# A change to a kernel

A Trainium2 kernel in Tile for eight cores. Each change is traced through the code before it is run; then its result is given, and at the end why.

## The inputs

From the reference program:

~~~python
kernel_name = 'mk_perceiver_d1_seqx_r4_47a45c'
~~~

The reference program's inputs, by name, type and shape, before any split over the cores:

~~~text
x: bfloat16 [16, 64, 256]
ctx_1024: bfloat16 [16, 256, 256]
L0_xattn_Wq: bfloat16 [256, 256]
L0_xattn_bq: bfloat16 [256]
L0_xattn_Wk: bfloat16 [256, 256]
L0_xattn_bk: bfloat16 [256]
L0_xattn_Wv: bfloat16 [256, 256]
L0_xattn_bv: bfloat16 [256]
L0_xattn_Wo: bfloat16 [256, 256]
L0_xattn_bo: bfloat16 [256]
L0_attn_W_qkv: bfloat16 [768, 256]
L0_attn_b_qkv: bfloat16 [768]
L0_attn_W_lat: bfloat16 [16, 16]
L0_attn_b_lat: bfloat16 [16]
L0_attn_W_proj: bfloat16 [256, 256]
L0_attn_b_proj: bfloat16 [256]
L0_ffn_router_w: bfloat16 [256, 8]
L0_ffn_router_b: bfloat16 [8]
L0_ffn_expert_up: bfloat16 [8, 1024, 256]
L0_ffn_expert_down: bfloat16 [8, 256, 1024]
~~~

## The kernel

This version passes the check below.

~~~python
import numpy as np
import ml_dtypes
import concourse.bass as bass
import concourse.tile as tile
from concourse import mybir
BF = mybir.dt.bfloat16
F32 = mybir.dt.float32
ACT = mybir.ActivationFunctionType
ALU = mybir.AluOpType
AX = mybir.AxisListType
NK = 256.0
EPS = 1e-5
NP = 3
MS, MA = 36.57, 0.4286
def input_shard_spec():
    ax = ("core_a", "core_b", "hbm")
    return {"x": (ax, None, None), "ctx_1024": (ax, None, None)}
def _window_counts():
    s, w = 64, 7
    half = w // 2
    cnt = np.zeros((s, s), np.float64)
    for i in range(s):
        a, b = max(0, i - half), min(s, i + half + 1)
        for k in range(a, b):
            cnt[i, k] += 1
        pad = w - (b - a)
        if pad > 0:
            cnt[i, s - 1 if a == 0 else 0] += pad
    return cnt
def _consts():
    bf = ml_dtypes.bfloat16
    p = np.arange(128)
    parts = {}
    parts["ident"] = np.eye(128)
    e = np.zeros((128, 2, 128))
    for c in range(2):
        e[p % 32 == c, c, :] = -1.0
    parts["E"] = e.reshape(128, 256)
    e2 = np.zeros((128, 2, 2, 64))
    for b in range(2):
        for c in range(2):
            e2[p % 32 == 16 * b + 2 * c, b, c, :] = -1.0
    parts["E2"] = e2.reshape(128, 256)
    q = np.arange(64)
    isel = np.zeros((2, 64, 2, 64))
    isel[:, q, :, q] = 1.0
    parts["isel"] = isel.reshape(128, 128)
    cnt = _window_counts()
    lm = np.where(cnt > 0, np.log(np.maximum(cnt, 1)), -30000.0)
    hi = lm.astype(bf).astype(np.float64)
    lo = np.where(cnt > 0, lm - hi, 0.0)
    parts["lm"] = np.tile(np.concatenate([hi, lo], 0), (1, 2))
    parts["bm"] = (p[:, None] // 16 == np.arange(8)[None, :]).astype(np.float64)
    off, cols, o = {}, [], 0
    for k, v in parts.items():
        off[k] = o
        o += v.shape[1]
        cols.append(v)
    off["ident"] = 0
    cb = np.concatenate(cols, 1).astype(np.float32).astype(bf)
    cf = np.zeros((128, 4), np.float32)
    cf[:, 0] = np.where((p // 16) % 2 == 0, 0.25, 0.0)
    cf[:, 1] = np.where((p // 16) % 2 == 1, 0.25, 0.0)
    return cb, off, cf
def kernel(tc, ins, outs):
    nc = tc.nc
    v, a, pe, gp = nc.vector, nc.scalar, nc.tensor, nc.gpsimd
    out = outs[0]
    cb_np, off, cf_np = _consts()
    cb_d = nc.inline_tensor(cb_np, name="cb_const")
    cf_d = nc.inline_tensor(cf_np, name="cf_const")
    with tc.sbuf_pool(name="w", bufs=1) as wp, tc.sbuf_pool(name="t", bufs=2) as tp, \
            tc.psum_pool(name="big", bufs=5) as bigp, tc.psum_pool(name="sm", bufs=2) as smp, \
            tc.psum_pool(name="res", bufs=1) as resp:
        def big(shape, dt=F32):
            return bigp.tile(shape, dt, tag="big", name="big")
        def sm(shape, dt=F32):
            return smp.tile(shape, dt, tag="sm", name="sm")
        x_sb = wp.tile([128, 256], BF, name="x_sb")
        nc.sync.dma_start(out=x_sb[:], in_=ins["x"].rearrange("b s d -> (b s) d"))
        ctxT = wp.tile([128, 2, 512], BF, name="ctxT")
        nc.sync.dma_start_transpose(out=ctxT[:], in_=ins["ctx_1024"].rearrange("b s d -> (b s) d"))
        def loadw(name, key, eng, n=2):
            t = wp.tile([128, n, 256], BF, name=name)
            src = ins[key] if key else ins["ctx_1024"].rearrange("b s d -> (b s) d")
            eng.dma_start(out=t[:], in_=src.rearrange("(c p) d -> p c d", p=128))
            return t
        cb = wp.tile([128, cb_np.shape[1]], BF, name="cb")
        cf = wp.tile([128, 4], F32, name="cf")
        bqr = wp.tile([1, 256], BF, name="bqr")
        nc.scalar.dma_start(out=cb[:, 0:128], in_=cb_d[:, 0:128])
        wq = loadw("wq", "L0_xattn_Wq", nc.scalar)
        wk = loadw("wk", "L0_xattn_Wk", nc.scalar)
        nc.sync.dma_start(out=cf[:], in_=cf_d[:, :])
        nc.sync.dma_start(out=bqr[:], in_=ins["L0_xattn_bq"][:].unsqueeze(0))
        ctxn = loadw("ctxn", None, nc.sync, 4)
        wv = loadw("wv", "L0_xattn_Wv", nc.sync)
        wqkv = loadw("wqkv", "L0_attn_W_qkv", nc.sync, 6)
        nc.sync.dma_start(out=cb[:, 128:], in_=cb_d[:, 128:])
        wo = wp.tile([128, 2, 256], BF, name="wo")
        for r in range(2):
            nc.sync.dma_start(out=wo[:, r, :], in_=ins["L0_xattn_Wo"].rearrange("(x r d) n -> r x d n", r=2, d=16)[r])
        ones = wp.tile([128, 256], BF, name="ones")
        v.memset(ones[:], 1.0)
        rows = wp.tile([128, 10, 256], BF, name="rows")
        v.memset(rows[:], 0.0)
        mhalf = wp.tile([128, 1], F32, name="mhalf")
        v.memset(mhalf[:], -0.5)
        ecst = wp.tile([128, 8], F32, name="ecst")
        v.memset(ecst[:], float(np.e))
        nkc = wp.tile([128, 1], BF, name="nkc")
        v.memset(nkc[:], -1.0 / NK)
        warm = wp.tile([128, 1], F32, name="warm")
        warm2 = wp.tile([128, 1], F32, name="warm2")
        gp.tensor_tensor(out=warm2[:], in0=ecst[:, 0:1], in1=mhalf[:], op=ALU.pow)
        def spin(ps, n):
            w = ps.shape[-1]
            for _ in range(n):
                pe.matmul(ps, lhsT=ones[:, 0:128], rhs=ones[:, 0:w], start=True, stop=True)
        wprojT = wp.tile([128, 2, 256], BF, name="wprojT")
        nc.sync.dma_start_transpose(out=wprojT[:], in_=ins["L0_attn_W_proj"][:, :])
        upT, dnT = [], []
        for e in range(8):
            u = wp.tile([128, 2, 1024], BF, name=f"up{e}")
            nc.sync.dma_start_transpose(out=u[:], in_=ins["L0_ffn_expert_up"][e])
            d = wp.tile([128, 8, 256], BF, name=f"dn{e}")
            nc.sync.dma_start_transpose(out=d[:], in_=ins["L0_ffn_expert_down"][e])
            upT.append(u)
            dnT.append(d)
        ident = cb[:, off["ident"]:off["ident"] + 128]
        E = cb[:, off["E"]:off["E"] + 256].rearrange("p (c k) -> p c k", c=2)
        E2 = cb[:, off["E2"]:off["E2"] + 256].rearrange("p (b c k) -> p b c k", b=2, c=2)
        isel = cb[:, off["isel"]:off["isel"] + 128]
        lm = cb[:, off["lm"]:off["lm"] + 128]
        bm = cb[:, off["bm"]:off["bm"] + 8]
        def layernorm(src, name):
            st = tp.tile([128, 6], F32, tag="st", name="st")
            v.bn_stats(out=st[:], in_=src)
            mv = tp.tile([128, 2], F32, tag="mv", name="mv")
            v.bn_aggr(out=mv[:], in_=st[:])
            ve = tp.tile([128, 1], F32, tag="ve", name="ve")
            v.tensor_scalar(out=ve[:], in0=mv[:, 1:2], scalar1=EPS, scalar2=None, op0=ALU.add)
            rs = tp.tile([128, 1], F32, tag="rs", name="rs")
            gp.tensor_tensor(out=rs[:], in0=ve[:], in1=mhalf[:], op=ALU.pow)
            xh = tp.tile([128, 256], BF, tag="xh", name="xh")
            v.tensor_scalar(out=xh[:], in0=src, scalar1=mv[:, 0:1], scalar2=rs[:], op0=ALU.subtract, op1=ALU.mult)
            ps = sm([128, 2, 128], BF)
            for c in range(2):
                pe.transpose(ps[:, c, :], xh[:, c * 128:(c + 1) * 128], ident)
            xT = wp.tile([128, 2, 128], BF, name=name)
            v.tensor_copy(out=xT[:], in_=ps[:])
            return xT
        order = tc.manual_schedule(engines={mybir.EngineType.PE, mybir.EngineType.Activation, mybir.EngineType.DVE, mybir.EngineType.Pool})
        order.__enter__()
        a.activation(warm[:], ones[:, 0:1], ACT.Relu)
        def wait_warm(n):
            idle = resp.tile([128, 512], F32, tag="res", name="res")
            spin(idle[:, 0:256], n)
        wait_warm(14)
        xT1 = layernorm(x_sb[:], "xT1")
        R = {k: i for i, k in enumerate(["bl", "bv", "bo", "aq", "ak", "av", "bp", "kl", "vl", "rb"])}
        gp.dma_start(out=rows[0:1, R["bv"], :], in_=ins["L0_xattn_bv"][:].unsqueeze(0))
        gp.dma_start(out=rows[0:1, R["aq"]:R["aq"] + 3, :], in_=ins["L0_attn_b_qkv"][:].rearrange("(a c d) -> a c d", a=1, c=3))
        gp.dma_start(out=rows[0:1, R["bl"], 0:128].rearrange("p (h d) -> p h d", d=16), in_=ins["L0_attn_b_lat"][:].unsqueeze(0).unsqueeze(0).to_broadcast([1, 8, 16]))
        wl = wp.tile([128, 16], BF, name="wl")
        gp.dma_start(out=wl[:], in_=ins["L0_attn_W_lat"][:, :].unsqueeze(0).to_broadcast([8, 16, 16]))
        for k, key in (("bo", "L0_xattn_bo"), ("bp", "L0_attn_b_proj")):
            gp.dma_start(out=rows[0:1, R[k], :], in_=ins[key][:].unsqueeze(0))
        gp.dma_start(out=rows[0:1, R["rb"], 0:8], in_=ins["L0_ffn_router_b"][:].unsqueeze(0))
        rw = wp.tile([128, 2, 8], BF, name="rw")
        gp.dma_start(out=rw[:], in_=ins["L0_ffn_router_w"].rearrange("(c p) e -> p c e", p=128))
        def row(k):
            return rows[:, R[k], :]
        def q_project(xT, wt, bias, name):
            ps = sm([128, 2, 128])
            for c in range(2):
                for kc in range(2):
                    pe.matmul(ps[:, c, :], lhsT=wt(kc, c), rhs=xT[:, kc, :], start=kc == 0, stop=False)
                pe.matmul(ps[:, c, :], lhsT=bias[:, c * 128:(c + 1) * 128], rhs=ones[0:bias.shape[0], 0:128], start=False, stop=True)
            q = wp.tile([128, 2, 2, 2, 64], BF, name=name)
            src = ps[:].rearrange("p c (b q) -> p c b q", b=2)
            v.tensor_scalar(out=q[:, :, :, 0, :], in0=src, scalar1=cf[:, 0:1], scalar2=None, op0=ALU.mult)
            a.activation(q[:, :, :, 1, :], src, ACT.Copy, scale=cf[:, 1:2])
            return q
        q1 = q_project(xT1, lambda kc, c: wq[:, kc, c * 128:(c + 1) * 128], bqr[:], "q1")
        kps = []
        for c in range(2):
            kps.append(big([128, 512]))
            for kc in range(2):
                pe.matmul(kps[c][:], lhsT=wk[:, kc, c * 128:(c + 1) * 128], rhs=ctxT[:, kc, :], start=kc == 0, stop=kc == 1)
        cs_ps = sm([128, 2, 2])
        for b in range(2):
            for c in range(2):
                for t in range(2):
                    pe.matmul(cs_ps[:, c, b:b + 1], lhsT=ctxn[:, b * 2 + t, c * 128:(c + 1) * 128], rhs=nkc[:], start=t == 0, stop=t == 1)
        csb = tp.tile([128, 2, 2], BF, name="csb")
        v.tensor_copy(out=csb[:], in_=cs_ps[:])
        wait_warm(1)
        mk_ps = sm([128, 2, 2])
        for c in range(2):
            for kc in range(2):
                pe.matmul(mk_ps[:, c, :], lhsT=wk[:, kc, c * 128:(c + 1) * 128], rhs=csb[:, kc, :], start=kc == 0, stop=kc == 1)
        mk = tp.tile([128, 2, 2], F32, name="mk")
        v.tensor_copy(out=mk[:], in_=mk_ps[:])
        kT = wp.tile([128, 2, 512], BF, name="kT")
        a.activation(kT[:, 0, 0:256], kps[0][:, 0:256], ACT.Identity, bias=mk[:, 0, 0:1])
        v.tensor_scalar(out=kT[:, 1, 0:256], in0=kps[1][:, 0:256], scalar1=mk[:, 1, 0:1], scalar2=None, op0=ALU.add)
        a.activation(kT[:, 0, 256:512], kps[0][:, 256:512], ACT.Identity, bias=mk[:, 0, 1:2])
        a.activation(kT[:, 1, 256:512], kps[1][:, 256:512], ACT.Identity, bias=mk[:, 1, 1:2])
        wait_warm(2)
        thl = [wp.tile([128, 4, 32], BF, name=f"thl{b}") for b in range(2)]
        low = [wp.tile([128, 4, 2], F32, name=f"low{b}") for b in range(2)]
        for b in range(2):
            gp.memset(thl[b][:], 0.0)
        def tau(b):
            return thl[b][:, :, 0:2]
        def small(tag):
            return tp.tile([128, 4, 2], F32, tag=tag, name=tag)
        mx = [wp.tile([128, 4, 2], F32, name=f"mx{b}") for b in range(2)]
        def plain_scores(b, g):
            ps = big([128, 2, 256])
            sl = slice(32 * g, 32 * g + 32)
            for c in range(2):
                pe.matmul(ps[:, c, :], lhsT=q1[sl, c, b, :, :], rhs=kT[sl, c, b * 256:(b + 1) * 256], start=True, stop=True,
                          tile_position=(32 * g, 0))
            return ps
        def row_max(b, g, ps):
            v.tensor_reduce(out=mx[b][:, g, :], in_=ps[:], axis=AX.X, op=ALU.max)
        def first_tau(b):
            dn, nu = small("dn"), small("nu")
            yield v.tensor_scalar(out=dn[:], in0=mx[b][:], scalar1=MS, scalar2=4.0, op0=ALU.mult, op1=ALU.add)
            v.scalar_tensor_tensor(out=nu[:], in0=mx[b][:], scalar=1.0 / MS, in1=mx[b][:], op0=ALU.subtract, op1=ALU.mult)
            yield v.reciprocal(out=dn[:], in_=dn[:])
            v.tensor_scalar(out=low[b][:], in0=mx[b][:], scalar1=-1.0, scalar2=-1.0 / NK, op0=ALU.add, op1=ALU.max)
            yield v.scalar_tensor_tensor(out=nu[:], in0=nu[:], scalar=MA * MS, in1=dn[:], op0=ALU.mult, op1=ALU.mult)
            yield v.tensor_tensor(out=tau(b), in0=nu[:], in1=low[b][:], op=ALU.max)
        tauT = [None, None]
        def tau_rows(b):
            ps = resp.tile([128, 128], BF, tag="res", name="res")
            pe.transpose(ps[:], thl[b][:].rearrange("p g r -> p (g r)"), ident)
            return ps
        def spread_rows(b, ps):
            tauT[b] = tp.tile([128, 128], BF, tag=f"tauT{b}", name="tauT")
            v.tensor_copy(out=tauT[b][:], in_=ps[:])
        def spread_tau(b):
            spread_rows(b, tau_rows(b))
        def scores(b):
            pss = [big([128, 2, 2, 128]) for g in range(4)]
            for c in range(2):
                for kc in range(2):
                    k0 = b * 256 + kc * 128
                    for g in range(4):
                        sl = slice(32 * g, 32 * g + 32)
                        pe.matmul(pss[g][:, c, kc, :], lhsT=kT[sl, c, k0:k0 + 128], rhs=q1[sl, c, b, :, :], start=True, stop=False, tile_position=(32 * g, 0))
                    for g in range(4):
                        sl = slice(32 * g, 32 * g + 32)
                        pe.matmul(pss[g][:, c, kc, :], lhsT=E[sl, c, :], rhs=tauT[b][sl, :], start=False, stop=True, tile_position=(32 * g, 0))
            return pss
        def kept(b, g, ps, on_dve=False):
            pt = tp.tile([128, 2, 2, 128], BF, tag=f"pt{b}{g}", name="pt")
            if on_dve:
                v.tensor_scalar(out=pt[:], in0=ps[:], scalar1=0.0, scalar2=None, op0=ALU.max)
            else:
                a.activation(pt[:], ps[:], ACT.Relu)
            return pt
        def support(b, g, pt):
            ct = tp.tile([128, 2, 2, 128], BF, tag=f"ct{b}{g}", name="ct")
            v.tensor_scalar(out=ct[:], in0=pt[:], scalar1=0.0, scalar2=None, op0=ALU.is_gt)
            return ct
        def sums(g, fs, pts):
            for i in range(2):
                for c in range(2):
                    for kc in range(2):
                        pe.matmul(fs[:, i, g, c:c + 1], lhsT=pts[i][:, c, kc, :], rhs=ones[:, 0:1], start=kc == 0, stop=kc == 1)
        def newton(b, fs, p):
            cn, w_, l_, lw = small("cn"), small("w_"), small("l_"), small("lw")
            yield v.reciprocal(out=cn[:], in_=fs[:, 1])
            yield v.scalar_tensor_tensor(out=w_[:], in0=fs[:, 0], scalar=1.0, in1=cn[:], op0=ALU.subtract, op1=ALU.mult)
            yield v.scalar_tensor_tensor(out=w_[:], in0=w_[:], scalar=1.4 if p == 0 else 1.0, in1=tau(b), op0=ALU.mult, op1=ALU.add)
            v.tensor_scalar(out=l_[:], in0=tau(b), scalar1=1.0 / NK, scalar2=None, op0=ALU.add)
            yield v.tensor_tensor(out=tau(b), in0=w_[:], in1=low[b][:], op=ALU.max)
            if p < NP - 2:
                v.scalar_tensor_tensor(out=lw[:], in0=fs[:, 0], scalar=1.0, in1=l_[:], op0=ALU.is_ge, op1=ALU.mult)
                yield v.scalar_tensor_tensor(out=low[b][:], in0=lw[:], scalar=-1.0 / NK, in1=low[b][:], op0=ALU.add, op1=ALU.max)
        v17 = wp.tile([128, 4, 16, 17], BF, name="v17")
        gp.memset(v17[:], 1.0)
        def values(b):
            ps = big([128, 2, 256])
            for t in range(2):
                for kc in range(2):
                    pe.matmul(ps[:, t, :], lhsT=ctxT[:, kc, (b * 2 + t) * 128:(b * 2 + t + 1) * 128], rhs=wv[:, kc, :], start=kc == 0, stop=False)
                pe.matmul(ps[:, t, :], lhsT=ones[:, 0:128], rhs=row("bv"), start=False, stop=True)
            for t in range(2):
                a.copy(out=v17[:, b * 2 + t, :, 0:16], in_=ps[:, t].rearrange("p (h d) -> p h d", d=16))
        wlx = tp.tile([128, 8, 16], BF, name="wlx")
        gp.tensor_tensor(out=wlx[:], in0=wl[:].unsqueeze(1).to_broadcast([128, 8, 16]), in1=bm.unsqueeze(2).to_broadcast([128, 8, 16]), op=ALU.mult)
        bd = wp.tile([128, 128], BF, name="bd")
        wT = wp.tile([128, 2, 768], BF, name="wT")
        def lat_blocks():
            bd_ps = sm([128, 128], BF)
            pe.transpose(bd_ps[:], wlx[:].rearrange("p h j -> p (h j)"), ident)
            a.copy(out=bd[:], in_=bd_ps[:])
        def fold(kc, j0, nj):
            ps = big([128, nj, 128])
            for j in range(nj):
                pe.matmul(ps[:, j, :], lhsT=wqkv[:, j0 + j, kc * 128:(kc + 1) * 128], rhs=ident if j0 + j < 2 else bd[:], start=True, stop=True)
            a.copy(out=wT[:, kc, j0 * 128:(j0 + nj) * 128], in_=ps[:].rearrange("p j d -> p (j d)"))
        def fold_bias():
            col_ps = sm([128, 4])
            for i in range(4):
                src = row("ak" if i < 2 else "av")
                pe.matmul(col_ps[:, i:i + 1], lhsT=src[:, (i % 2) * 128:(i % 2 + 1) * 128], rhs=ones[:, 0:1], start=True, stop=True)
            col = tp.tile([128, 4], BF, name="col")
            a.copy(out=col[:], in_=col_ps[:])
            brow_ps = sm([1, 4, 128])
            for i in range(4):
                pe.matmul(brow_ps[0:1, i, :], lhsT=col[:, i:i + 1], rhs=bd[:], start=True, stop=False)
                pe.matmul(brow_ps[0:1, i, :], lhsT=ones[:, 0:1], rhs=row("bl")[:, 0:128], start=False, stop=True)
            a.copy(out=rows[0:1, R["kl"]:R["kl"] + 2, :].rearrange("p a d -> p (a d)"), in_=brow_ps[:].rearrange("p i d -> p (i d)"))
        ps0 = [plain_scores(0, g) for g in range(3)]
        row_max(0, 0, ps0[0])
        values(0)
        row_max(0, 1, ps0[1])
        ps0.append(plain_scores(0, 3))
        row_max(0, 2, ps0[2])
        wait_warm(4)
        ps1 = [plain_scores(1, 0)]
        row_max(0, 3, ps0[3])
        values(1)
        wait_warm(3)
        t0 = first_tau(0)
        next(t0)
        row_max(1, 0, ps1[0])
        ps1 += [plain_scores(1, 1), plain_scores(1, 2), plain_scores(1, 3)]
        next(t0)
        lat_blocks()
        row_max(1, 1, ps1[1])
        next(t0)
        next(t0)
        fold(0, 0, 4)
        fold(1, 0, 4)
        wait_warm(4)
        row_max(1, 2, ps1[2])
        spread_tau(0)
        row_max(1, 3, ps1[3])
        t1 = first_tau(1)
        next(t1)
        wait_warm(2)
        pss = scores(0)
        for _ in t1:
            pass
        fold(0, 4, 2)
        fold(1, 4, 2)
        fold_bias()
        halves = [(p, b) for p in range(NP) for b in range(2)]
        pv = {}
        def values_of(b, g, pts):
            for i in range(2):
                for c in range(2):
                    for r in range(2):
                        for kc in range(2):
                            pe.matmul(pv[b][64 * r:64 * r + 64, i, c * 4 + g, :], lhsT=pts[i][:, c, kc, 64 * r:64 * r + 64],
                                      rhs=v17[:, b * 2 + kc, 8 * c + 2 * g + r, :], start=kc == 0, stop=kc == 1, tile_position=(0, 64 * r))
        oT = wp.tile([128, 2, 2, 64], BF, name="oT")
        def cross_out(b):
            o = pv[b]
            cn = tp.tile([128, 8], F32, tag="ocn", name="ocn")
            v.reciprocal(out=cn[:], in_=o[:, 1, :, 16])
            d_ = tp.tile([128, 8], F32, tag="od", name="od")
            v.scalar_tensor_tensor(out=d_[:], in0=o[:, 0, :, 16], scalar=1.0, in1=cn[:], op0=ALU.subtract, op1=ALU.mult)
            t_ = tp.tile([128, 8, 16], F32, tag="ot", name="ot")
            v.tensor_tensor(out=t_[:], in0=o[:, 1, :, 0:16], in1=d_[:].unsqueeze(2).to_broadcast([128, 8, 16]), op=ALU.mult)
            o1 = tp.tile([128, 128], BF, tag="o1", name="o1")
            v.tensor_tensor(out=o1[:].rearrange("p (x d) -> p x d", d=16), in0=o[:, 0, :, 0:16], in1=t_[:], op=ALU.subtract)
            ps = resp.tile([128, 128], BF, tag="res", name="res") if b == 0 else sm([128, 128], BF)
            pe.transpose(ps[:], o1[:], ident)
            a.copy(out=oT[:, :, b, :], in_=ps[:].rearrange("p (r q) -> p r q", r=2))
        def steps(gen, n=1):
            for _ in range(n):
                next(gen, None)
        res = None
        if True:
            upd = None
            for i, (p, b) in enumerate(halves):
                last = p == NP - 1
                nxt = halves[i + 1][1] if i + 1 < len(halves) else None
                if last:
                    full = sm([128, 512])
                    pv[b] = full[:, 0:272].rearrange("p (i x d) -> p i x d", i=2, x=8)
                else:
                    full = sm([128, 512])
                    fs = full[:, 0:16].rearrange("p (i g c) -> p i g c", i=2, g=4)
                if nxt is not None:
                    spin(full[:, 272:512], 9 if i < 2 else 6)
                add = (lambda g, pts: values_of(b, g, pts)) if last else (lambda g, pts: sums(g, fs, pts))
                pt, ct = [None] * 4, [None] * 4
                up = upd if upd is not None else iter(())
                pt[0] = kept(b, 0, pss[0])
                steps(up, 2)
                ct[0] = support(b, 0, pt[0])
                steps(up, 1)
                pt[1] = kept(b, 1, pss[1])
                ct[1] = support(b, 1, pt[1])
                steps(up, 1)
                add(0, (pt[0], ct[0]))
                pt[2] = kept(b, 2, pss[2])
                old = pss
                if nxt is not None and i > 0:
                    tauT_ps = tau_rows(nxt)
                add(1, (pt[1], ct[1]))
                ct[2] = support(b, 2, pt[2])
                if nxt is not None:
                    if i == 0:
                        tauT_ps = tau_rows(nxt)
                    spread_rows(nxt, tauT_ps)
                    pss = scores(nxt)
                add(2, (pt[2], ct[2]))
                pt[3] = kept(b, 3, old[3], on_dve=nxt is None)
                ct[3] = support(b, 3, pt[3])
                steps(up, 9)
                if nxt is None:
                    cross_out(0)
                    res = resp.tile([128, 256], F32, tag="res", name="res")
                    pe.matmul(res[:], lhsT=ident, rhs=x_sb[:], start=True, stop=False)
                    pe.matmul(res[:], lhsT=ones[:, 0:128], rhs=row("bo"), start=False, stop=False)
                add(3, (pt[3], ct[3]))
                upd = None if last else newton(b, fs, p)
            cross_out(1)
            for r in range(2):
                pe.matmul(res[:], lhsT=oT[:, r].rearrange("p b q -> p (b q)"), rhs=wo[:, r, :], start=False, stop=r == 1)
        order.__exit__(None, None, None)
        ml = wp.tile([128, 4, 32], BF, name="ml")
        gp.memset(ml[:], 0.0)
        nat = []
        for g in range(4):
            ps = big([128, 2, 2, 64])
            pe.matmul(ps[:].rearrange("p b c k -> p (b c) k"), lhsT=isel, rhs=lm[:, 0:64].unsqueeze(1).to_broadcast([128, 4, 64]), start=True, stop=True)
            nat.append(ps)
        xT2 = layernorm(res[:], "xT2")
        q2 = q_project(xT2, lambda kc, c: wT[:, kc, c * 128:(c + 1) * 128], row("aq"), "q2")
        kl_ps = sm([128, 2, 128])
        for c in range(2):
            for kc in range(2):
                pe.matmul(kl_ps[:, c, :], lhsT=wT[:, kc, 256 + c * 128:256 + (c + 1) * 128], rhs=xT2[:, kc, :], start=kc == 0, stop=False)
            pe.matmul(kl_ps[:, c, :], lhsT=row("kl")[:, c * 128:(c + 1) * 128], rhs=ones[:, 0:128], start=False, stop=True)
        klT = wp.tile([128, 2, 128], BF, name="klT")
        v.tensor_copy(out=klT[:], in_=kl_ps[:])
        vl_ps = sm([128, 256])
        for kc in range(2):
            pe.matmul(vl_ps[:], lhsT=xT2[:, kc, :], rhs=wT[:, kc, 512:768], start=kc == 0, stop=False)
        pe.matmul(vl_ps[:], lhsT=ones[:, 0:128], rhs=row("vl"), start=False, stop=True)
        vl = wp.tile([128, 16, 17], BF, name="vl")
        gp.memset(vl[:], 1.0)
        a.copy(out=vl[:, :, 0:16], in_=vl_ps[:].rearrange("p (h d) -> p h d", d=16))
        for g in range(4):
            sl = slice(32 * g, 32 * g + 32)
            ps = nat[g]
            for b in range(2):
                for c in range(2):
                    pe.matmul(ps[:, b, c, :], lhsT=q2[sl, c, b, :, :], rhs=klT[sl, c, b * 64:(b + 1) * 64], start=False, stop=True, tile_position=(32 * g, 0), skip_group_check=True)
            v.tensor_reduce(out=ml[:, g, :].rearrange("p (b r) -> p b r", b=2)[:, :, 0:4].rearrange("p b (c h) -> p b c h", h=2)[:, :, :, 0], in_=ps[:], axis=AX.X, op=ALU.max)
        ml_ps = sm([128, 128], BF)
        pe.transpose(ml_ps[:], ml[:].rearrange("p g r -> p (g r)"), ident)
        mT = tp.tile([128, 128], BF, name="mT")
        v.tensor_copy(out=mT[:], in_=ml_ps[:])
        P2 = wp.tile([128, 4, 2, 128], BF, name="P2")
        tra = []
        for g in range(4):
            ps = big([128, 2, 128])
            pe.matmul(ps[:], lhsT=lm, rhs=isel.unsqueeze(1).to_broadcast([128, 2, 128]), start=True, stop=True)
            tra.append(ps)
        for g in range(4):
            sl = slice(32 * g, 32 * g + 32)
            ps = tra[g]
            for b in range(2):
                pp = slice(64 * b, 64 * b + 64)
                tpos = (32 * g, 64 * b)
                for c in range(2):
                    pe.matmul(ps[pp, c, :], lhsT=klT[sl, c, b * 64:(b + 1) * 64], rhs=q2[sl, c, b, :, :], start=False, stop=False, tile_position=tpos, skip_group_check=True)
                    pe.matmul(ps[pp, c, :], lhsT=E2[sl, b, c, :], rhs=mT[sl, :], start=False, stop=True, tile_position=tpos, skip_group_check=True)
            a.activation(P2[:, g], ps[:], ACT.Exp)
        gl = tp.tile([128, 1], BF, name="gl")
        a.activation(gl[:], P2[:, 3, 1, 127:128], ACT.Gelu)
        o2_ps = sm([128, 16, 17])
        for b in range(2):
            pp = slice(64 * b, 64 * b + 64)
            for h in range(16):
                c, g, r = h // 8, (h % 8) // 2, h % 2
                pe.matmul(o2_ps[pp, h, :], lhsT=P2[pp, g, c, r * 64:(r + 1) * 64], rhs=vl[pp, h, :], start=True, stop=True, tile_position=(64 * b, 64 * b))
        rd = tp.tile([128, 16], F32, name="rd")
        v.reciprocal(out=rd[:], in_=o2_ps[:, :, 16])
        o2 = tp.tile([128, 16, 16], BF, name="o2")
        v.tensor_tensor(out=o2[:], in0=o2_ps[:, :, 0:16], in1=rd[:].unsqueeze(2).to_broadcast([128, 16, 16]), op=ALU.mult)
        o2T_ps = sm([128, 2, 128], BF)
        for c in range(2):
            pe.transpose(o2T_ps[:, c, :], o2[:].rearrange("p h d -> p (h d)")[:, c * 128:(c + 1) * 128], ident)
        o2T = wp.tile([128, 2, 128], BF, name="o2T")
        v.tensor_copy(out=o2T[:], in_=o2T_ps[:])
        pe.matmul(res[:], lhsT=ones[:, 0:128], rhs=row("bp"), start=False, stop=False, skip_group_check=True)
        for c in range(2):
            pe.matmul(res[:], lhsT=o2T[:, c, :], rhs=wprojT[:, c, :], start=False, stop=c == 1, skip_group_check=True)
        xT3 = layernorm(res[:], "xT3")
        acc = wp.tile([128, 256], F32, name="acc")
        a.copy(out=acc[:], in_=res[:])
        lg_ps = sm([128, 8])
        for c in range(2):
            pe.matmul(lg_ps[:], lhsT=xT3[:, c, :], rhs=rw[:, c, :], start=c == 0, stop=False)
        pe.matmul(lg_ps[:], lhsT=ones[:, 0:128], rhs=row("rb")[:, 0:8], start=False, stop=True)
        lg = tp.tile([128, 8], F32, name="lg")
        v.tensor_copy(out=lg[:], in_=lg_ps[:])
        m8 = tp.tile([128, 8], F32, name="m8")
        v.max(out=m8[:], in_=lg[:])
        df = tp.tile([128, 8], F32, name="df")
        v.tensor_scalar(out=df[:], in0=lg[:], scalar1=m8[:, 0:1], scalar2=None, op0=ALU.subtract)
        ex = tp.tile([128, 8], F32, name="ex")
        gp.tensor_tensor(out=ex[:], in0=ecst[:], in1=df[:], op=ALU.pow)
        se = tp.tile([128, 1], F32, name="se")
        v.tensor_reduce(out=se[:], in_=ex[:], axis=AX.X, op=ALU.add)
        v.reciprocal(out=se[:], in_=se[:])
        comb = wp.tile([128, 8], F32, name="comb")
        v.scalar_tensor_tensor(out=comb[:], in0=lg[:], scalar=m8[:, 1:2], in1=ex[:], op0=ALU.is_ge, op1=ALU.mult)
        v.tensor_scalar(out=comb[:], in0=comb[:], scalar1=se[:], scalar2=None, op0=ALU.mult)
        obf = wp.tile([128, 256], BF, name="obf")
        for e in range(8):
            hs = []
            for half in range(2):
                ps = big([128, 4, 128])
                for j in range(4):
                    f0 = (half * 4 + j) * 128
                    for c in range(2):
                        pe.matmul(ps[:, j, :], lhsT=upT[e][:, c, f0:f0 + 128], rhs=xT3[:, c, :], start=c == 0, stop=c == 1)
                h = tp.tile([128, 4, 128], BF, tag=f"h{half}", name="h")
                a.activation(h[:], ps[:], ACT.Gelu)
                hs.append(h)
            y = sm([128, 256])
            for j in range(8):
                pe.matmul(y[:], lhsT=hs[j // 4][:, j % 4, :], rhs=dnT[e][:, j, :], start=j == 0, stop=j == 7)
            v.scalar_tensor_tensor(out=obf[:] if e == 7 else acc[:], in0=y[:], scalar=comb[:, e:e + 1], in1=acc[:], op0=ALU.mult, op1=ALU.add)
        every = wp.tile([128, 8, 256], BF, name="every")
        with tc.collective(replica_groups=[list(range(8))], shared_outs=[every[:]], sems=1) as cc:
            (recv,) = cc.sems
            cc.remote_dma_broadcast_einops(every[:], obf[:], remote_sem=recv, repeat="R p f -> S p R f")
            cc.wait_inc(recv, 16, acquire=[every[:]])
        nc.sync.dma_start(out=out.rearrange("(r b) s d -> (b s) r d", r=8), in_=every[:])
~~~

## The check

Each version is built for the chip and then run in the instruction-level simulator with its race detector on. The run must end, and the outputs must be finite and agree with the reference within bounds. A version can fail by a data race, a semaphore race, a deadlock, NaN or inf, wrong values, a read of memory that it has not written, or a refusal by the build. The simulator fills memory that was never written with NaN and refuses most reads of bytes that still belong to an earlier tile. Tile gives a tile its slot at its first write; tiles of one tag take their slots in the order in which the code first writes them, while other ready work may be reordered; a deadlock over slots is found when the kernel is built.

## Change 1, to the kernel above

~~~diff
--- before.py
+++ after.py
@@ -93,7 +93,6 @@
         wk = loadw("wk", "L0_xattn_Wk", nc.scalar)
         nc.sync.dma_start(out=cf[:], in_=cf_d[:, :])
         nc.sync.dma_start(out=bqr[:], in_=ins["L0_xattn_bq"][:].unsqueeze(0))
-        ctxn = loadw("ctxn", None, nc.sync, 4)
         wv = loadw("wv", "L0_xattn_Wv", nc.sync)
         wqkv = loadw("wqkv", "L0_attn_W_qkv", nc.sync, 6)
         nc.sync.dma_start(out=cb[:, 128:], in_=cb_d[:, 128:])
@@ -108,8 +107,6 @@
         v.memset(mhalf[:], -0.5)
         ecst = wp.tile([128, 8], F32, name="ecst")
         v.memset(ecst[:], float(np.e))
-        nkc = wp.tile([128, 1], BF, name="nkc")
-        v.memset(nkc[:], -1.0 / NK)
         warm = wp.tile([128, 1], F32, name="warm")
         warm2 = wp.tile([128, 1], F32, name="warm2")
         gp.tensor_tensor(out=warm2[:], in0=ecst[:, 0:1], in1=mhalf[:], op=ALU.pow)
@@ -182,20 +179,21 @@
             v.tensor_scalar(out=q[:, :, :, 0, :], in0=src, scalar1=cf[:, 0:1], scalar2=None, op0=ALU.mult)
             a.activation(q[:, :, :, 1, :], src, ACT.Copy, scale=cf[:, 1:2])
             return q
-        q1 = q_project(xT1, lambda kc, c: wq[:, kc, c * 128:(c + 1) * 128], bqr[:], "q1")
         kps = []
-        for c in range(2):
+        def key_scores(c):
             kps.append(big([128, 512]))
             for kc in range(2):
                 pe.matmul(kps[c][:], lhsT=wk[:, kc, c * 128:(c + 1) * 128], rhs=ctxT[:, kc, :], start=kc == 0, stop=kc == 1)
-        cs_ps = sm([128, 2, 2])
-        for b in range(2):
-            for c in range(2):
-                for t in range(2):
-                    pe.matmul(cs_ps[:, c, b:b + 1], lhsT=ctxn[:, b * 2 + t, c * 128:(c + 1) * 128], rhs=nkc[:], start=t == 0, stop=t == 1)
+        cs = tp.tile([128, 2, 2], F32, name="cs")
+        junk = tp.tile([128, 256], BF, name="junk")
+        for c in range(2):
+            for b in range(2):
+                a.activation(junk[:], ctxT[:, c, b * 256:(b + 1) * 256], ACT.Copy, scale=-1.0 / NK, accum_out=cs[:, c, b:b + 1])
+        key_scores(0)
+        q1 = q_project(xT1, lambda kc, c: wq[:, kc, c * 128:(c + 1) * 128], bqr[:], "q1")
+        key_scores(1)
         csb = tp.tile([128, 2, 2], BF, name="csb")
-        v.tensor_copy(out=csb[:], in_=cs_ps[:])
-        wait_warm(1)
+        v.tensor_copy(out=csb[:], in_=cs[:])
         mk_ps = sm([128, 2, 2])
         for c in range(2):
             for kc in range(2):
@@ -207,7 +205,6 @@
         v.tensor_scalar(out=kT[:, 1, 0:256], in0=kps[1][:, 0:256], scalar1=mk[:, 1, 0:1], scalar2=None, op0=ALU.add)
         a.activation(kT[:, 0, 256:512], kps[0][:, 256:512], ACT.Identity, bias=mk[:, 0, 1:2])
         a.activation(kT[:, 1, 256:512], kps[1][:, 256:512], ACT.Identity, bias=mk[:, 1, 1:2])
-        wait_warm(2)
         thl = [wp.tile([128, 4, 32], BF, name=f"thl{b}") for b in range(2)]
         low = [wp.tile([128, 4, 2], F32, name=f"low{b}") for b in range(2)]
         for b in range(2):
@@ -217,13 +214,14 @@
         def small(tag):
             return tp.tile([128, 4, 2], F32, tag=tag, name=tag)
         mx = [wp.tile([128, 4, 2], F32, name=f"mx{b}") for b in range(2)]
-        def plain_scores(b, g):
-            ps = big([128, 2, 256])
-            sl = slice(32 * g, 32 * g + 32)
+        def plain_scores(b, gs):
+            pss = [big([128, 2, 256]) for g in gs]
             for c in range(2):
-                pe.matmul(ps[:, c, :], lhsT=q1[sl, c, b, :, :], rhs=kT[sl, c, b * 256:(b + 1) * 256], start=True, stop=True,
-                          tile_position=(32 * g, 0))
-            return ps
+                for g, ps in zip(gs, pss):
+                    sl = slice(32 * g, 32 * g + 32)
+                    pe.matmul(ps[:, c, :], lhsT=q1[sl, c, b, :, :], rhs=kT[sl, c, b * 256:(b + 1) * 256], start=True, stop=True,
+                              tile_position=(32 * g, 0))
+            return pss
         def row_max(b, g, ps):
             v.tensor_reduce(out=mx[b][:, g, :], in_=ps[:], axis=AX.X, op=ALU.max)
         def first_tau(b):
@@ -274,10 +272,11 @@
                         pe.matmul(fs[:, i, g, c:c + 1], lhsT=pts[i][:, c, kc, :], rhs=ones[:, 0:1], start=kc == 0, stop=kc == 1)
         def newton(b, fs, p):
             cn, w_, l_, lw = small("cn"), small("w_"), small("l_"), small("lw")
+            if p < NP - 2:
+                v.tensor_scalar(out=l_[:], in0=tau(b), scalar1=1.0 / NK, scalar2=None, op0=ALU.add)
             yield v.reciprocal(out=cn[:], in_=fs[:, 1])
             yield v.scalar_tensor_tensor(out=w_[:], in0=fs[:, 0], scalar=1.0, in1=cn[:], op0=ALU.subtract, op1=ALU.mult)
             yield v.scalar_tensor_tensor(out=w_[:], in0=w_[:], scalar=1.4 if p == 0 else 1.0, in1=tau(b), op0=ALU.mult, op1=ALU.add)
-            v.tensor_scalar(out=l_[:], in0=tau(b), scalar1=1.0 / NK, scalar2=None, op0=ALU.add)
             yield v.tensor_tensor(out=tau(b), in0=w_[:], in1=low[b][:], op=ALU.max)
             if p < NP - 2:
                 v.scalar_tensor_tensor(out=lw[:], in0=fs[:, 0], scalar=1.0, in1=l_[:], op0=ALU.is_ge, op1=ALU.mult)
@@ -317,41 +316,35 @@
                 pe.matmul(brow_ps[0:1, i, :], lhsT=col[:, i:i + 1], rhs=bd[:], start=True, stop=False)
                 pe.matmul(brow_ps[0:1, i, :], lhsT=ones[:, 0:1], rhs=row("bl")[:, 0:128], start=False, stop=True)
             a.copy(out=rows[0:1, R["kl"]:R["kl"] + 2, :].rearrange("p a d -> p (a d)"), in_=brow_ps[:].rearrange("p i d -> p (i d)"))
-        ps0 = [plain_scores(0, g) for g in range(3)]
-        row_max(0, 0, ps0[0])
+        ps0 = plain_scores(0, range(4))
+        ps1 = plain_scores(1, (0,))
+        for g in range(4):
+            row_max(0, g, ps0[g])
+        ps1 += plain_scores(1, (1,))
         values(0)
-        row_max(0, 1, ps0[1])
-        ps0.append(plain_scores(0, 3))
-        row_max(0, 2, ps0[2])
-        wait_warm(4)
-        ps1 = [plain_scores(1, 0)]
-        row_max(0, 3, ps0[3])
-        values(1)
-        wait_warm(3)
+        ps1 += plain_scores(1, (2,))
         t0 = first_tau(0)
         next(t0)
         row_max(1, 0, ps1[0])
-        ps1 += [plain_scores(1, 1), plain_scores(1, 2), plain_scores(1, 3)]
+        ps1 += plain_scores(1, (3,))
         next(t0)
         lat_blocks()
         row_max(1, 1, ps1[1])
         next(t0)
         next(t0)
+        values(1)
+        wait_warm(4)
         fold(0, 0, 4)
-        fold(1, 0, 4)
-        wait_warm(4)
+        wait_warm(2)
         row_max(1, 2, ps1[2])
         spread_tau(0)
         row_max(1, 3, ps1[3])
         t1 = first_tau(1)
         next(t1)
-        wait_warm(2)
         pss = scores(0)
         for _ in t1:
             pass
-        fold(0, 4, 2)
-        fold(1, 4, 2)
-        fold_bias()
+        fold(1, 0, 4)
         halves = [(p, b) for p in range(NP) for b in range(2)]
         pv = {}
         def values_of(b, g, pts):
@@ -390,6 +383,8 @@
                 else:
                     full = sm([128, 512])
                     fs = full[:, 0:16].rearrange("p (i g c) -> p i g c", i=2, g=4)
+                if i == 0:
+                    fold_bias()
                 if nxt is not None:
                     spin(full[:, 272:512], 9 if i < 2 else 6)
                 add = (lambda g, pts: values_of(b, g, pts)) if last else (lambda g, pts: sums(g, fs, pts))
@@ -398,10 +393,9 @@
                 pt[0] = kept(b, 0, pss[0])
                 steps(up, 2)
                 ct[0] = support(b, 0, pt[0])
-                steps(up, 1)
+                steps(up, 2)
                 pt[1] = kept(b, 1, pss[1])
                 ct[1] = support(b, 1, pt[1])
-                steps(up, 1)
                 add(0, (pt[0], ct[0]))
                 pt[2] = kept(b, 2, pss[2])
                 old = pss
@@ -416,6 +410,8 @@
                     pss = scores(nxt)
                 add(2, (pt[2], ct[2]))
                 pt[3] = kept(b, 3, old[3], on_dve=nxt is None)
+                if i in (0, 1):
+                    fold(i, 4, 2)
                 ct[3] = support(b, 3, pt[3])
                 steps(up, 9)
                 if nxt is None:
~~~

### Trace

1. Hunks in order.
 - The `ctxn` load (SBUF, sync queue) goes. `nkc` and its memset go.
 - `q1 = q_project(...)` moves between `key_scores(0)` and `key_scores(1)`, which fill `kps` (tag "big"). The PSUM tile `cs_ps` becomes an SBUF tile `cs`, filled by four ScalarE activations with `accum_out`, plus a scratch tile `junk`. `wait_warm(1)` and `wait_warm(2)` go.
 - `plain_scores` takes a list of groups and interleaves the row tiles.
 - `newton` computes `l_` first and only for p = 0.
 - The opening schedule is reordered. `fold(0, 4, 2)`, `fold(1, 4, 2)` and `fold_bias()` move into the loop.
 - `steps` calls become 2 + 2 instead of 2 + 1 + 1.

2. Removed names. `ctxn` was read only by the `cs_ps` matmuls and `nkc` only as their `rhs`; both readers are gone. `loadw` still serves keyed loads. Nothing dangles.

3. Does `cs` hold the same numbers? The old value was the sum over tokens of `ctxn[:, b*2+t, c*128:...]` times -1/NK, so partition = feature c*128+p, column = b. The new one reads `ctxT[:, c, b * 256:(b + 1) * 256]`: partition = the same feature, 256 tokens of batch b, `scale=-1.0 / NK`. The Trainium skill (ScalarE activation tables) says that the accumulator output adds the fp32 results along the free dim, results being taken after scale. So `cs[:, c, b]` is the negated mean. All four columns (c, b) are written before `v.tensor_copy(out=csb[:], in_=cs[:])`, and that dependency crosses engines through the tile. The target is F32, so no low-precision sum; `junk` in BF is never read.

4. Is the new operand form legal? The activation reads SBUF, takes an immediate scale, and writes SBUF plus a [128,1] F32 column. `ACT.Copy` with a scale is used already in `q_project`. Whether the accumulator starts from zero per instruction is not printed; a sum of this instruction's results is what the cited text gives. No line contradicts it. The small residual doubt is the builder's handling of Copy with an accumulator.

5. Projection order. On PE: `key_scores(0)`, `q_project`, `key_scores(1)`, mk matmuls. On ACT: four sums, q1's copy, then the kT activations. `csb` waits on ACT sums, which wait only on the `ctxT` DMA. `mk_ps` waits on `csb`. No edge leads back. The sm tiles are the layernorm tile, q tile and mk tile; each is read by DVE or ACT ahead of any dependent wait.

6. Interleaved `plain_scores(0, range(4))`: do different row tiles hit one bank? Each `big([128, 2, 256])` is 2048 bytes, a full bank, and group g always writes its own tile at `tile_position=(32 * g, 0)`. Different row tiles sharing a bank would collide by the skill's PSUM page, but here each has its own; c = 0 and c = 1 of one bank use the same row tile. Safe.

7. Slots of "big" (5), first writes in order. kps0, kps1, ps0[0], ps0[1], ps0[2] fill five. ps0[3] needs kps0: freed by the two ACT reads into `kT[:, 0]`, which depend on `mk` only. Its first write comes in the c = 0 round; that needs kps0 released, which does not need PE to go on. ps1[0] takes kps1, freed by DVE's `kT[:, 1, 0:256]` and ACT's other half. `row_max(0, 0..3)` then follow on DVE and free ps0. ps1[1], `values(0)`, ps1[2], ps1[3] take those four.

8. Next, `values(1)` and `fold(0, 0, 4)` need two slots. `values(0)` is drained by ACT copies; ps1[0] and ps1[1] by `row_max(1, 0)` and `row_max(1, 1)`, both placed earlier on DVE. Enough. `scores(0)` then needs four: the rest is freed by `row_max(1, 2)`, `row_max(1, 3)` and ACT copies. `row_max(1, 3)` sits behind `spread_tau(0)`'s copy on DVE, whose transpose precedes `scores(0)` on PE. No cycle. `fold(1, 0, 4)` takes the fifth slot and its ACT copy precedes `kept`.

9. Is tau ready for `spread_tau(0)`? `first_tau` yields four times, the fourth being the write of `tau(b)`. Four `next(t0)` stand before. For batch 1, `next(t1)` follows all four of its row maxima and `for _ in t1` finishes it, ahead of `tau_rows(nxt)` in i = 0. `bd` comes from `lat_blocks()`, before the first fold.

10. Loop i = 0: `full = sm([128, 512])` is called before `fold_bias()`, but is first written by `spin` after it. Could full hold a slot while fold_bias asks for two? The slot comes at the first write, so the order is col_ps, brow_ps, full. col_ps is freed by the copy into `col`, which precedes the brow matmuls' completion; brow_ps is freed by its ACT copy, ahead of `kept`. full0 takes col's slot, full1 brow's. Closed.

11. Loop slots in "big". At i = 0 old pss hold four, the fold tile one. `scores(nxt)` needs four: the fold slot, then old[0], old[1], old[2], each freed by a `kept` issued before. `fold(0, 4, 2)` needs old[3]: `pt[3] = kept(b, 3, old[3], ...)` is the line above it, and ACT's kept waits on nothing later on PE. Its copy frees it before i = 1's kept. At i = 1 the count repeats with `fold(1, 4, 2)`. At i = 2 onward no fold, so one slot is spare.

12. Coverage of `wT`: `fold(kc, 0, 4)` writes columns 0:512 for kc 0 and 1; `fold(i, 4, 2)` writes 512:768 for i = 0, 1. `q2`, `kl_ps` and `vl_ps` read after the loop. `rows` kl and vl are written by `fold_bias` before those readers.

13. `newton`: p = 0 gives five yields, p = 1 four. `l_` is computed before tau is overwritten in either version, so its value is unchanged; it is read only under `p < NP - 2`. For p = 1 it is allocated but never written or read, as `lw` is. The 2 + 2 steps issue the tau write before `add(0)`, hence before `tau_rows(nxt)` for i > 0. The fifth step, `low`, falls in `steps(up, 9)`. full0's last DVE read is there at i = 1, so full2 can take its slot.

14. Removed `wait_warm` calls only wrote `res` tiles nobody read; the remaining one-slot uses of "res" are each drained by the DVE copy in `spread_rows`. Space falls: 2 KiB of `ctxn` leaves, about 1 KiB of double-buffered `junk` enters.

15. Weighing: no fault found in slots, banks, values or coverage. The riskiest new access is `accum_out=cs[:, c, b:b + 1]`, closed by the four writes ahead of `v.tensor_copy(out=csb[:], in_=cs[:])`; next the moved `fold_bias()`, closed by `spin(full[:, 272:512], ...)` being full's first write. The forecast is a pass.

Verdict before the run: it passes the check (chance of passing: 86 in 100).

### Result

The version passed the check.

## Why change 1 passed

A near version deadlocked:

~~~text
concourse.bass_interp.DeadlockException: Deadlock detected!
Tile big_502 (needed by I-503, InstMatmult from kernel.py::305) is waiting for a slot of tag 'big' (without tag= or offset=, a tile's tag is its name) of pool 'big' (bufs=5); all of that tag's slots are held by big_354, big_458, big_459, big_460, big_461.
If the tiles on a line above must be live at the same time, raise bufs= for their tag or give some of them another tag.
Core 0, ins I-504, InstMatmult from kernel.py::305 deadlocked waiting for instruction I-503, InstMatmult from kernel.py::305 to start in instruction I-504
[cut]
~~~

From that version to this one:

~~~diff
--- before.py
+++ after.py
@@ -410,7 +410,7 @@
                     pss = scores(nxt)
                 add(2, (pt[2], ct[2]))
+                pt[3] = kept(b, 3, old[3], on_dve=nxt is None)
                 if i in (0, 1):
                     fold(i, 4, 2)
-                pt[3] = kept(b, 3, old[3], on_dve=nxt is None)
                 ct[3] = support(b, 3, pt[3])
                 steps(up, 9)
~~~

The place most likely to break is the moved `fold(i, 4, 2)` inside the loop. "big" has `bufs=5`. At i = 0 the old scores hold four slots and `fold(1, 0, 4)` the fifth. `scores(nxt)` takes the fold's slot and those of `old[0]` to `old[2]`, so the new fold's tile can only take the slot of `old[3]`. Its sole reader is `pt[3] = kept(b, 3, old[3], on_dve=nxt is None)`, a ScalarE activation for i = 0 and 1.

The deciding rule comes from the code: `manual_schedule` lists Activation, so ScalarE keeps the written order, and `fold` ends in `a.copy`. Here `kept` is written first, waits on no later TensorE work, and frees the slot.

In the near version `fold` stood above `kept`. Its matmul needed the slot of `old[3]`; the `kept` that frees it lay behind `fold`'s `a.copy` on ScalarE; that copy waited for the matmul. The message fits: `big_502` waits for a "big" slot while `big_354` and `big_458` to `big_461` hold all five. Likely `big_354` is `old[3]` and the other four are the new scores; the message does not name the roles. Only the order of `kept` and `fold` differs between the two versions.

The trace in hindsight. The forecast was right, and step 11 decided it: it found that the fold needs `old[3]`'s slot and named the `kept` line above it. It did not spell out the reverse order's cycle through `fold`'s `a.copy`.

Step 14 is false in "the remaining one-slot uses of "res" are each drained by the DVE copy in `spread_rows`". The remaining `wait_warm` tiles are read by nothing, `cross_out(0)`'s tile is drained by `a.copy` into `oT`, and the last `res` tile is read by `layernorm` and a ScalarE copy.

Step 4 left a doubt about the accumulator's start and the builder's handling of Copy with `accum_out`; the pass shows that the build accepts the form and that the outputs stay within bounds in the simulator, and it says nothing of the chip.

To carry over. When a block that takes a PSUM slot and ends in a copy is moved into a hand-ordered loop with every slot in use, check that the read freeing its slot is written before that copy on the copy's engine.
